# A change to a kernel

A Trainium2 kernel in raw Bass for eight cores. Each change is traced through the code before it is run; then its result is given, and at the end why.

## The inputs

From the reference program:

~~~python
kernel_name = 'mk_seq_postln_d1_jaxref_4096_dffe32'
def setup_inputs(seed: int = 0):
    np.random.seed(seed)
    _w = jnp.asarray
    def _L0_attn_setup():
        import jax, jax.numpy as jnp
        import numpy as np
        EMB_DIM = 4096
        N_HEADS = 32
        QKV_DIM = EMB_DIM // N_HEADS
        B, S = (4, 4096)
        key = jax.random.key(seed)
        ks = jax.random.split(key, 7)
        std = 1.0 / np.sqrt(EMB_DIM)
        x = jax.random.normal(ks[0], (B, S, EMB_DIM), dtype=jnp.float32)
        Wq = jax.random.normal(ks[1], (EMB_DIM, QKV_DIM, N_HEADS), dtype=jnp.float32) * std
        bq = jnp.zeros((QKV_DIM, N_HEADS), dtype=jnp.float32)
        Wk = jax.random.normal(ks[2], (EMB_DIM, QKV_DIM, 1), dtype=jnp.float32) * std
        bk = jnp.zeros((QKV_DIM, 1), dtype=jnp.float32)
        Wv = jax.random.normal(ks[3], (EMB_DIM, QKV_DIM, 1), dtype=jnp.float32) * std
        bv = jnp.zeros((QKV_DIM, 1), dtype=jnp.float32)
        return {'x': x, 'Wq': Wq, 'bq': bq, 'Wk': Wk, 'bk': bk, 'Wv': Wv, 'bv': bv}
    _L0_attn_in = _L0_attn_setup()
    def _L0_ffn_setup():
        import jax, jax.numpy as jnp
        import numpy as np
        SCALING = 32.0 / 16.0
        key = jax.random.key(seed)
        ks = jax.random.split(key, 7)
        B, T, D, O, R, E = (4, 2048, 4096, 4096, 16, 8)
        x = jax.random.normal(ks[0], (B, T, D), dtype=jnp.float32)
        base_W = jax.random.normal(ks[1], (O, D), dtype=jnp.float32) * D ** (-0.5)
        base_b = jax.random.normal(ks[2], (O,), dtype=jnp.float32) * 0.01
        router_W = jax.random.normal(ks[3], (2 * E - 1, D), dtype=jnp.float32) * D ** (-0.5)
        router_b = jax.random.normal(ks[4], (2 * E - 1,), dtype=jnp.float32) * 0.01
        A = jax.random.normal(ks[5], (E, R, D), dtype=jnp.float32) * D ** (-0.5)
        Bm = jax.random.normal(ks[6], (E, O, R), dtype=jnp.float32) * R ** (-0.5)
        assigned_idx = 0
        others = [i for i in range(E) if i != assigned_idx]
        expert_map = jnp.array([assigned_idx] * E + others, dtype=jnp.int32)
        return {'x': x, 'base_W': base_W, 'base_b': base_b, 'router_W': router_W, 'router_b': router_b, 'A': A, 'B': Bm, 'expert_map': expert_map}
    _L0_ffn_in = _L0_ffn_setup()
    _d = {
        "L0_attn_x": _L0_attn_in["x"],
        "L0_attn_Wq": _L0_attn_in["Wq"],
        "L0_attn_bq": _L0_attn_in["bq"],
        "L0_attn_Wk": _L0_attn_in["Wk"],
        "L0_attn_bk": _L0_attn_in["bk"],
        "L0_attn_Wv": _L0_attn_in["Wv"],
        "L0_attn_bv": _L0_attn_in["bv"],
        "L0_ffn_base_W": _L0_ffn_in["base_W"],
        "L0_ffn_base_b": _L0_ffn_in["base_b"],
        "L0_ffn_router_W": _L0_ffn_in["router_W"],
        "L0_ffn_router_b": _L0_ffn_in["router_b"],
        "L0_ffn_A": _L0_ffn_in["A"],
        "L0_ffn_B": _L0_ffn_in["B"],
        "L0_ffn_expert_map": _L0_ffn_in["expert_map"],
    }
    _x0 = _d["L0_attn_x"]
    _d["L0_attn_x"] = jax.random.normal(jax.random.fold_in(jax.random.key(seed), 1), (2, 8192, 4096), dtype=_x0.dtype)
    del _x0
    return _d
~~~

## The kernel

This version passes the check below. Parts that the changes do not touch are left out, as marked.

~~~python
from contextlib import ExitStack
import numpy as np
import ml_dtypes
import concourse.bass as bass
import concourse.mybir as mybir
from concourse.bass_utils import run_bass_kernel_spmd
F32 = mybir.dt.float32
BF16 = mybir.dt.bfloat16
I32 = mybir.dt.int32
AF = mybir.ActivationFunctionType
ALU = mybir.AluOpType
AX = mybir.AxisListType
NT = 2048
T = 16
NCH = 32
D = 4096
NHS = 16
HW = 256
SCALE_Q = 1.0 / float(np.sqrt(128.0))
EPS = 1e-5
NQP = 64
AHEAD = 7
SUMMED = 11
NSTEP = 8 * T
ZCOLS = 13 * HW
NJ = 6
def bf(a):
    return np.ascontiguousarray(a).astype(ml_dtypes.bfloat16)
class Sem:
    def __init__(self, nc, st, name):
        self.h = st.enter_context(nc.semaphore(name))
        self.n = 0
    def inc(self, instr, amount=1):
        instr.then_inc(self.h, amount)
        self.n += amount
        return self.n
class Ring:
    def __init__(self, nc, st, name, r):
        self.s = [Sem(nc, st, f"{name}{i}") for i in range(r)]
        self.r = r
        self.i = 0
    def issue(self, eng, out, in_):
        self.s[self.i % self.r].inc(eng.dma_start(out, in_), 16)
        self.i += 1
    def landed(self, eng, i):
        eng.wait_ge(self.s[i % self.r].h, 16 * (i // self.r + 1))
def ahead_order():
    order = [(0, 0), (0, 1), (1, 0), (1, 1)]
    for t in range(2, 12):
        order += [(0, t), (1, t)]
    assert len(order) == 24
    order += [(0, t) for t in range(12, 16)]
    order += [(1, t) for t in range(12, 16)]
    for h in range(2, AHEAD):
        order += [(h, t) for t in range(T)]
    return order
def gemm_mms(n):
    return 18 + n % 2
def beside_order():
    per = sum(gemm_mms(n) for n in range(NSTEP)) / NSTEP
    total = sum(gemm_mms(n) for n in range(NSTEP)) // NCH
    left = {h: list(range(T)) for h in range(AHEAD, 12)}
    order = []
    h = AHEAD
    for j in range(total):
        s0, s1 = j * NCH / per, (j + 1) * NCH / per
        raw = [t for t in left[h] if s1 <= 8 * (t + 1) + 1 and h < SUMMED]
        has = [t for t in left[h] if s0 >= 8 * (t + 1) + 6]
        t = max(raw) if raw else min(has)
        left[h].remove(t)
        order.append((h, t, not raw))
        if not left[h]:
            h += 1
    assert h == 11, h
    return order, left[11]
BESIDE, REST = beside_order()
JOBS = [("z", h, t, False) for h, t in ahead_order()]
NA = len(JOBS)
JOBS += [("z", h, t, o) for h, t, o in BESIDE]
NB = len(JOBS)
AFTER = [("z", 11, t, True) for t in REST[:4]]
AFTER += [("ar", None, 0, True), ("z", 11, REST[4], True), ("ar", None, 1, True),
          ("z", 11, REST[5], True), ("ar", None, 2, True), ("ar", None, 3, True)]
assert len(REST) == 6
for _t in range(T):
    AFTER.append(("d", 12, _t, True))
    if _t + 4 < T:
        AFTER.append(("ar", None, _t + 4, True))
JOBS += AFTER
NJOB = len(JOBS)
RAW = {(h, t): not o for kind, h, t, o in JOBS if kind == "z"}
FIRST, FINAL = {}, {}
RAWEND = {}
STORE = {}
BY_ACT, BY_DVE, BY_AR = {}, {}, {}
# ... lines 96 to 108 left out
NSTORE = len(STORE)
SLOT = {h: h % 2 for h in range(14)}
SLOT[14], SLOT[15] = 2, 0
TURN = {}
for _h in range(NHS):
    TURN[_h] = sum(1 for g in range(_h) if SLOT[g] == SLOT[_h])
START = np.concatenate([[0], np.cumsum([gemm_mms(n) for n in range(NSTEP)])]).tolist()
def done_step(k):
    e = (k - NA + 1) * NCH
    return next(n for n in range(NSTEP) if START[n + 1] >= e)
W_BEFORE = {2: 2, 3: 8, 4: 20, 5: 33, 6: 46}
V_AFTER = {7: 0, 15: 1, 28: 2, 31: 3}
NZA = 8
W_TILE = {h: (done_step(FINAL[h - 2]) + 2) // 8 + 1 for h in (9, 10, 11, 12)}
assert max(W_TILE.values()) < T, W_TILE
SUM_AT = {9: W_TILE[9] + 1, 10: W_TILE[10] + 1}
def row_home(t):
    return t if t < 6 else t - 6
SLOTS_U = (4, 9, 14, 19, 24, 29)
SLOTS_V = (10, 21)
PER = [0, 0, 7, 7, 7] + [8] * 9 + [3, 0]
assert sum(PER) == NJ * T
ROWS_AFTER = {0: [3], 1: [4], 2: [5], 3: [6], 4: [7], 5: [8], 6: [9, 10], 7: [11], 8: [12],
              9: [13], 10: [14], 11: [15]}
def build_program():
    nc = bass.Bass("TRN2", target_bir_lowering=False, dynamic_dma_scratch_size=4096)
    def dram(name, shape, dt=F32, kind="ExternalInput"):
        return nc.dram_tensor(name, shape, dt, kind=kind).ap()
# ... lines 137 to 162 left out
    iota_h = nc.inline_tensor(bf(np.tile(io.reshape(1, 120), (128, 1))), "c_iota")
    st = ExitStack()
    with st:
        st.enter_context(nc.allow_low_precision(reason="sums in float32, rounded once as stored"))
        mk = lambda name: Sem(nc, st, name)
        base0 = ((nc.sbuf_base + 31) // 32) * 32
        top = nc.sbuf_usable_end
        mem = {}
        def place(at, *what):
            for name, n, dt in what:
                sz = n * (2 if dt is BF16 else 4)
                mem[name] = nc.alloc_sbuf_tensor_at(name, [128, n], dt, offset=at)
                at += (sz + 31) // 32 * 32
            assert at <= top, (what[-1][0], at, top)
            return at
        at = place(base0, ("xT", T * D, BF16))
        wat = at
        at = place(at, ("w0", NCH * HW, BF16), ("w1", NCH * HW, BF16))
        at = place(at, ("wr", SUMMED * HW, BF16), ("std", T, F32), ("ep2", T, F32),
                   ("bn2", T * 54, F32), ("mv2", 2 * T, F32), ("ln2", T, F32), ("rs2", T, F32), ("nmn", T, F32),
                   ("nm2", T, F32))
        regQ = at
        at = place(regQ, ("qk", T * 256, BF16))
        place(regQ, *[(f"wqs{i}", 2048, BF16) for i in range(4)])
        regT = at
        at = place(regT + 8192, ("wqk", NCH * 258, BF16), ("wv", NCH * 128, BF16),
                   ("biasqk", 256, F32))
        regV = at
        at = place(regV, ("vT", NT, BF16))
        place(at, *[(f"za{i}", HW, BF16) for i in range(NZA)])
        at = place(at, *[(f"zo{i}", HW, BF16) for i in range(4)])
        b1 = place(regT, ("qe0", 2048, BF16), ("qe1", 2048, BF16), ("p0", 2048, BF16),
                   ("p1", 2048, BF16), ("dmask", 2048, BF16), ("vm0", 512, BF16),
                   ("vm1", 512, BF16), ("e0", 128, F32), ("ou0", 128, F32))
        wvat = regT + 8192 + NCH * 258 * 2
        assert b1 <= wvat
        b1 = place(wvat, *[(f"km{i}{x}", 128, BF16) for i in range(2) for x in range(2)],
                   ("qm0", 128, BF16), ("qm1", 128, BF16), ("nm", 128, BF16),
                   ("nmsw", 128, BF16), ("tq0", 128, BF16), ("tq1", 128, BF16))
        after_attention = b1
        place(b1, ("t1q", 128, F32))
        b1 = place(b1, ("e1", 128, F32), ("ou1", 128, F32), ("rc", 64, F32))
        place(b1, ("dmask0", 2048, BF16))
        b1 = place(b1, ("sq", 2048, BF16))
        assert b1 <= wvat + NCH * 128 * 2
        b1 = place(b1, ("onef", 128, F32), ("oneb", 128, BF16), ("sxb", 128, F32))
        assert b1 <= regV, (b1, regV)
        place(at, ("sr0", 512, BF16), ("sr1", 512, BF16), ("idm", 128, BF16), ("idf", 128, F32),
              ("sel", 6, F32), ("sxn", T, F32), ("var1", T, F32), ("lnv", T, F32),
              ("rst", T, F32), ("epsc", 1, F32), ("bvc", 1, F32), ("bqc", 1, F32),
              ("bqs", 32, F32), ("kmx", 1, F32), ("kmn", 1, F32))
        c1 = place(regT, ("btb", D, BF16), ("bb8", D, BF16))
        regC = c1
        c1 = place(regC, ("arw", NCH * 143, BF16))
        c1 = place(c1, ("ars0", 143, F32), ("ars1", 143, F32), ("ars2", 143, F32))
        assert c1 <= after_attention, (c1, after_attention)
        c2 = place(regV, ("rbb", 15, F32), ("iota", 120, BF16), ("emi", 15, I32), ("emf", 15, F32),
                   ("oh", 120, F32),
                   ("lg0", 15, F32), ("lg1", 15, F32), ("nmx0", 1, F32), ("nmx1", 1, F32),
                   ("er0", 15, F32), ("er1", 15, F32), ("sme0", 1, F32), ("sme1", 1, F32),
                   ("rcp", 1, F32), ("m8", 8, F32), ("rest", 15, F32), ("ps", 15, F32),
                   ("w8x", 120, F32), ("w8", 8, F32), ("hb0", 128, BF16), ("hb1", 128, BF16))
        assert c2 <= regV + 2 * NT, (c2, regV)
        place(regC, ("w2", NCH * HW, BF16))
        f1 = regC + NCH * HW * 2
        place(f1, ("tm0", 512, F32), ("tm1", 512, F32), *[(f"yo{i}", 512, F32) for i in range(3)])
        w2at = regC
        w12n = (w2at - (wat + NCH * HW * 2)) // 2 + NCH * HW
# ... lines 231 to 236 left out
        pS = [st.enter_context(nc.psum_tensor(f"pS{i}", [128, 1024], F32)).ap() for i in range(2)]
        pN = st.enter_context(nc.psum_tensor("pN", [128, 512], F32)).ap()
        pM = st.enter_context(nc.psum_tensor("pM", [128, 512], F32)).ap()
        pF = [st.enter_context(nc.psum_tensor(f"pF{i}", [128, 512], F32)).ap() for i in range(2)]
        pC = [pS[0][:, 0:512], pS[0][:, 512:1024], pS[1][:, 0:512], pS[1][:, 512:1024]]
        pV = [pN, pM]
        xT = m["xT"].rearrange("p (t c n) -> p t c n", t=T, c=NCH)
        W = [m[f"w{i}"].rearrange("p (c n) -> p c n", c=NCH) for i in range(3)]
        wqk = m["wqk"].rearrange("p (c n) -> p c n", c=NCH)
        wv = m["wv"].rearrange("p (c n) -> p c n", c=NCH)
        arw = m["arw"].rearrange("p (c n) -> p c n", c=NCH)
        qk = m["qk"].rearrange("p (t n) -> p t n", t=T)
        bn2 = m["bn2"].rearrange("p (t n) -> p t n", t=T)
        vT, WRt, idm, idf = m["vT"], m["wr"], m["idm"], m["idf"]
        QE = [m["qe0"], m["qe1"]]
        PB = [m["p0"], m["p1"]]
        KM = [[m["km00"], m["km01"]], [m["km10"], m["km11"]]]
        QM = [m["qm0"], m["qm1"]]
        low_, high_ = m["sel"][:, 0:1], m["sel"][:, 1:2]
        m4_ = [m["sel"][:, 2 + j:3 + j] for j in range(4)]
        def oT(t):
            return qk[:, t, 0:128]
        def hwT(t):
            return qk[:, t, 128:256]
        def slab(h, lo, hi):
            if h in (13, 14):
                return bass.AP(w12h, (h - 13) * (w12n - NCH * HW) + lo * HW,
                               [[w12n, 128], [HW, hi - lo], [1, HW]])
            return W[SLOT[h]][:, lo:hi, :]
        def w12(c):
            return bass.AP(w12h, c * HW, [[w12n, 128], [w12n - NCH * HW, 2], [1, HW]])
        s_id = mk("s_id"); s_idm = mk("s_idm"); s_bq = mk("s_bq"); s_bqr = mk("s_bqr"); s_bqp = mk("s_bqp")
        s_bqk = mk("s_bqk"); s_bv = mk("s_bv"); s_kv = mk("s_kv"); s_wv = mk("s_wv"); s_one = mk("s_one")
# ... lines 270 to 282 left out
        s_km = mk("s_km"); s_vm = mk("s_vm"); s_qx = mk("s_qx"); s_s = mk("s_s")
        s_ex = mk("s_ex"); s_nd = mk("s_nd"); s_xt = mk("s_xt"); s_tr = mk("s_tr")
        s_dv = mk("s_dv"); s_mn = mk("s_mn"); s_sx = mk("s_sx"); s_ot = mk("s_ot"); s_fold = mk("s_fold")
        s_sq = mk("s_sq"); s_vr = mk("s_vr"); s_vs = mk("s_vs"); s_lnv = mk("s_lnv")
        s_std = mk("s_std"); s_v = mk("s_v")
        s_ar = mk("s_ar"); s_bt = mk("s_bt"); s_c3 = mk("s_c3"); s_b8 = mk("s_b8")
# ... lines 289 to 295 left out
        def w_landed(eng, h, j):
            eng.wait_ge(s_w[SLOT[h]][j].h, 16 * (TURN[h] + 1))
        def evicted(eng, k):
            if k in BY_ACT:
                eng.wait_ge(s_ge.h, BY_ACT[k] + 1)
            elif k in BY_DVE:
                eng.wait_ge(s_gd.h, BY_DVE[k] + 1)
            else:
                eng.wait_ge(s_ga.h, BY_AR[k] + 1)
        def corr_jobs(t):
            return range(sum(PER[:t]), sum(PER[:t + 1]))
        with nc.Block() as blk:
            @blk.gpsimd
            def _(g):
                def load_w(h):
                    s = SLOT[h]
                    if h >= 2 and h != 14:
                        before = [x for x in range(h) if SLOT[x] == s][-1]
                        g.wait_ge(s_g.h, FINAL[before] + 1)
                        if before < SUMMED:
                            g.wait_ge(s_wr.h, 4 * (before + 1))
                    for j in range(4):
                        s_w[s][j].inc(g.dma_start(slab(h, 8 * j, 8 * j + 8),
                                                  wt_d[h, :, 8 * j:8 * j + 8, :]), 16)
# ... lines 320 to 346 left out
                def km(a):
                    if a >= 2:
                        g.wait_ge(s_s.h, 8 * (a - 1))
                    k_ = qk[:, a, 128:256]
                    s_km.inc(g.tensor_scalar(out=KM[a % 2][0], in0=k_, scalar1=low_, scalar2=high_,
                                             op0=ALU.mult, op1=ALU.add))
                    s_km.inc(g.tensor_scalar(out=KM[a % 2][1], in0=k_, scalar1=high_, scalar2=low_,
                                             op0=ALU.mult, op1=ALU.add))
# ... lines 355 to 368 left out
                def vm(H):
                    a, hf = H // 2, H % 2
                    if H >= 2:
                        g.wait_ge(s_nd.h, 4 * (H - 1))
                    dst = bass.AP(mem[f"vm{H % 2}"], 0, [[512, 128], [132, 4], [32, 4], [1, 4]])
                    src = vT[:, a * 128:a * 128 + 128].rearrange(
                        "p (g f s j) -> p f s g j", g=4, f=2, s=4)[:, hf]
                    s_vm.inc(g.tensor_copy(dst, src))
                vm(0)
                vm(1)
                for a in range(T):
# ... lines 380 to 382 left out
                    if a + 1 < T:
                        km(a + 1)
                        vm(2 * a + 2)
                        vm(2 * a + 3)
                g.wait_ge(s_nd.h, NSTEP)
                for half in range(2):
                    cs = slice(16 * half, 16 * half + 16)
# ... lines 390 to 409 left out
                def store_z(k):
                    kind, h, t, o = JOBS[k]
                    evicted(sy, k)
                    ring, zo = (r_za, f"za{k % NZA}") if k < NA else (r_z, f"zo{(STORE[k] - NA) % 4}")
                    ring.issue(sy, z_d[t * 128:t * 128 + 128, h * HW:h * HW + HW], m[zo])
# ... lines 415 to 442 left out
                def load_row(t):
                    if t < 6:
                        sy.wait_ge(s_vv.h, t + 1)
                    elif t < 12:
                        sy.wait_ge(s_y.h, 8 * (t - 6) + 8)
                    else:
                        sy.wait_ge(s_vv.h, t - 5)
                    r = slice(t * 128, t * 128 + 128)
                    s_row[t % 6][0].inc(sy.dma_start(rows[t][:, 0:1536], z_d[r, 0:1536]), 16)
                    s_row[t % 6][1].inc(sy.dma_start(rows[t][:, 1536:ZCOLS], z_d[r, 1536:ZCOLS]), 16)
# ... lines 453 to 479 left out
            def _(te):
                def mm(k, c):
                    kind, h, t, o = JOBS[k]
                    out = pF[k % 2]
                    if c == 0:
                        if k < 32 and t > 0:
                            te.wait_ge(s_x[t].h, 16)
                        if k >= 2:
                            evicted(te, k - 2)
                        if o:
                            te.wait_ge(s_fold.h, t + 1)
                        if kind == "ar" and t == 0:
                            te.wait_ge(s_ar.h, 32)
                    if k == 0 and c % 8 == 0:
                        te.wait_ge(s_x0[c // 8].h, 16)
                    if h is not None and k == FIRST[h]:
                        if c % 8 == 0:
                            w_landed(te, h, c // 8)
                        if c == 2 * h:
                            te.wait_ge(s_eye.h, h + 1)
                    if kind == "ar":
                        ins = te.matmul(out[:, 0:143], xT[:, t, c, :], arw[:, c, :],
                                        start=(c == 0), stop=(c == NCH - 1))
                        if c == NCH - 1:
                            s_g.inc(ins)
                        return
                    ins = te.matmul(out[:, 0:HW], xT[:, t, c, :], W[SLOT[h]][:, c, :],
                                    start=(c == 0), stop=(kind == "z" and c == NCH - 1))
                    if c < NCH - 1:
                        return
                    if kind == "d":
                        if t == 0:
                            te.wait_ge(s_bt.h, 16)
                        te.wait_ge(s_hte.h, t + 1)
                        ins = te.matmul(out[:, 0:HW], hwT(t), m["btb"][:, h * HW:h * HW + HW],
                                        start=False, stop=True)
                    s_g.inc(ins)
                def values(gq):
                    bank = pN if gq % 2 == 0 else pM
                    if gq == 0:
                        te.wait_ge(s_wv.h, 32)
                    if gq >= 2:
                        te.wait_ge(s_ve.h, gq - 1)
                    for c in range(NCH):
                        ins = te.matmul(bank.rearrange("p (t n) -> p t n", t=4), wv[:, c, :],
                                        xT[:, 4 * gq:4 * gq + 4, c, :],
                                        start=(c == 0), stop=(c == NCH - 1))
                    s_vq.inc(ins)
                for k in range(NA):
                    for c in range(NCH):
# ... lines 530 to 532 left out
                    if k == NA - 12:
                        te.wait_ge(s_bqr.h, 1)
                        te.wait_ge(s_id.h, 32)
                        te.wait_ge(s_ve.h, 4)
                        s_bqp.inc(te.matmul(pN[:, 0:128], m["biasqk"][:, 0:128], idf,
                                            start=True, stop=True))
                te.wait_ge(s_kv.h, 32)
                te.wait_ge(s_wqr.h, NQP)
                te.wait_ge(s_one.h, 1)
                for t in range(T):
                    if t >= 2:
                        te.wait_ge(s_qe.h, t - 1)
                    for c in range(NCH):
                        ins = te.matmul(pS[t % 2][:, 0:257], xT[:, t, c, :], wqk[:, c, 0:257],
                                        start=(c == 0), stop=(c == NCH - 1))
                    s_q.inc(ins)
                def scores(n):
                    a, hf, s = n // 8, (n // 4) % 2, n % 4
                    if s == 0:
                        te.wait_ge(s_km.h, 2 * a + 2)
                        te.wait_ge(s_qx.h, 2 * a + hf + 1)
                    if n >= 1:
                        te.wait_ge(s_ex.h, 2 * n)
                    else:
                        te.wait_ge(s_qe.h, T)
                    for g in range(4):
                        r = slice(32 * g, 32 * g + 32)
                        ins = te.matmul(pC[g], KM[a % 2][hf][r, :],
                                        QE[hf][r, s * 512:s * 512 + 512], start=True, stop=True)
                    s_s.inc(ins)
                def reduce_p(n):
                    H, s = n // 4, n % 4
                    te.wait_ge(s_ex.h, 2 * n + 2)
                    if s == 0:
                        te.wait_ge(s_vm.h, H + 1)
                        if H == 0:
                            te.wait_ge(s_pz.h, 6)
                            te.wait_ge(s_ve.h, 4)
                        else:
                            te.wait_ge(s_xt.h, H)
                    for g in range(4):
                        b = (s * 4 + g) * 32
                        ins = te.matmul(pN[32 * g:32 * g + 32, :], m[f"vm{H % 2}"][:, b:b + 32],
                                        PB[n % 2][:, g * 512:g * 512 + 512],
                                        start=(s == 0), stop=(s == 3))
                    s_nd.inc(ins)
                def turn_e(H):
                    te.wait_ge(s_xt.h, H + 1)
                    if H == 0:
                        te.wait_ge(s_id.h, 32)
                        te.wait_ge(s_ve.h, 4)
                    elif H % 2 == 0:
                        te.wait_ge(s_ot.h, H // 2)
                    elif H >= 3:
                        te.wait_ge(s_vs.h, H // 2)
                    else:
                        te.wait_ge(s_dv.h, 1)
                    s_tr.inc(te.transpose(pM[:, 0:128], m[f"e{H % 2}"], idf))
                def mean_o(a):
                    te.wait_ge(s_dv.h, 2 * a + 2)
                    te.wait_ge(s_sx.h, a + 1)
                    te.matmul(pM[:, 0:128], m["onef"], m[f"ou{a % 2}"], start=True, stop=False)
                    s_mn.inc(te.matmul(pM[:, 0:128], m["sxb"], idf, start=False, stop=True))
                def var_x(a, after):
                    te.wait_ge(s_sq.h, a + 1)
                    te.wait_ge(s_dv.h, after)
                    te.matmul(pM, m["oneb"], m["sr0"], start=True, stop=False)
                    s_vr.inc(te.matmul(pM, m["oneb"], m["sr1"], start=False, stop=True))
                def turn_h(t):
                    te.wait_ge(s_hw.h, t + 1)
                    if t >= 1:
                        te.wait_ge(s_hte.h, t)
                    else:
                        te.wait_ge(s_vs.h, T)
                    s_ht.inc(te.matmul(pM[:, 0:128], m[f"hb{t % 2}"], idm, start=True, stop=True))
                k, c = NA, 0
                for n in range(NSTEP):
                    a, i = n // 8, n % 8
                    scores(n)
                    if n >= 1 and n % 4 != 1:
                        reduce_p(n - 1)
                    for x in range(gemm_mms(n)):
                        if n % 4 == 1 and x == 8:
                            reduce_p(n - 1)
                        mm(k, c)
                        c += 1
                        if c == NCH:
                            k, c = k + 1, 0
                        if x == 9:
                            if i == 1 and a >= 1:
                                turn_e(2 * a - 1)
                            if i == 2 and a >= 1:
                                mean_o(a - 1)
                            if i == 5:
                                turn_e(2 * a)
                            if i == 0 and a >= 2:
                                var_x(a - 2, 2 * a - 1)
                assert k == NB and c == 0
                reduce_p(NSTEP - 1)
                for k in range(NB, NJOB):
                    kind, h, t, o = JOBS[k]
                    for c in range(NCH):
                        mm(k, c)
                        if k == NB and c == 8:
                            var_x(T - 2, 2 * T - 1)
                        if k == NB and c == 28:
                            turn_e(2 * T - 1)
                        if k == NB + 1 and c == 16:
                            mean_o(T - 1)
                        if k == NB + 5 and c == 24:
                            te.wait_ge(s_ot.h, T)
                            var_x(T - 1, 2 * T)
                        if k == FIRST[12] - 1 and c == 16:
                            turn_h(0)
                        if kind == "d" and t + 1 < T and c == 16:
                            turn_h(t + 1)
                def unit_u(t):
# ... lines 650 to 655 left out
                    for c in range(NCH):
                        if t == 0:
# ... lines 658 to 662 left out
                            if c == 28:
                                te.wait_ge(s_eye.h, 15)
                        te.matmul(out.rearrange("p (j n) -> p j n", j=2), xT[:, t, c, :], w12(c),
                                  start=(c == 0), stop=False)
                        if t >= 2 and c in SLOTS_U:
                            slot(t, SLOTS_U.index(c))
                    s_u.inc(te.matmul(out, hwT(t), m["btb"][:, 13 * HW:15 * HW],
                                      start=False, stop=True))
                def unit_v(t):
                    out = pV[t % 2][:, 0:HW]
# ... lines 673 to 678 left out
                    for c in range(NCH):
                        if t == 0:
                            if c % 8 == 0:
                                w_landed(te, 15, c // 8)
                            if c == 30:
                                te.wait_ge(s_eye.h, 16)
                        te.matmul(out, xT[:, t, c, :], W[0][:, c, :], start=(c == 0), stop=False)
                        if t >= 2 and c in SLOTS_V:
                            slot(t, len(SLOTS_U) + SLOTS_V.index(c))
                    s_vv.inc(te.matmul(out, hwT(t), m["btb"][:, 15 * HW:16 * HW],
                                       start=False, stop=True))
                def corr(i):
                    t, j = i // NJ, i % NJ
# ... lines 692 to 694 left out
                    else:
                        te.wait_ge(s_ex.h, 2 * NSTEP)
                    raw = [x for x in range(2) if RAW[(2 * j + x, t)]]
                    parts = [(0, 2, bool(raw))] if len(raw) != 1 else \
                        [(1 - raw[0], 2 - raw[0], False), (raw[0], raw[0] + 1, True)]
                    for x0, x1, fix in parts:
                        here = bank[:, x0 * HW:x1 * HW]
                        cols = slice(j * 512 + x0 * HW, j * 512 + x1 * HW)
                        ins = te.matmul(here, hwT(t), m["btb"][:, cols], start=True, stop=not fix)
                        if fix:
                            ins = te.matmul(here, oT(t), WRt[:, cols], start=False, stop=True)
                    s_c.inc(ins)
                def slot(t, q):
                    todo = corr_jobs(t)
                    if q < len(todo):
                        corr(todo[q])
# ... lines 711 to 719 left out
            def _(sc):
# ... lines 721 to 733 left out
                            r_z.landed(sc, i - 4)
                    s_ge.inc(sc.activation(zo, pF[k % 2][:, 0:HW], AF.Copy))
                def evict_v(gq):
                    if gq == 0:
                        sc.wait_ge(s_bv.h, 16)
                    sc.wait_ge(s_vq.h, gq + 1)
                    bank = pN if gq % 2 == 0 else pM
                    s_ve.inc(sc.activation(vT[:, gq * 512:gq * 512 + 512], bank, AF.Identity,
                                           bias=m["bvc"]))
                for k in range(NA):
                    evict_z(k)
                    if k in V_AFTER:
                        evict_v(V_AFTER[k])
                def expo(n):
                    sc.wait_ge(s_s.h, n + 1)
                    if n >= 2:
                        sc.wait_ge(s_nd.h, n - 1)
                    for x in range(2):
                        s_ex.inc(sc.activation(PB[n % 2][:, x * 1024:x * 1024 + 1024], pS[x],
                                               AF.Exp, scale=SCALE_Q))
                def deviation(a):
                    sc.wait_ge(s_vs.h, a + 1)
                    s_lnv.inc(sc.activation(m["lnv"][:, a:a + 1], m["var1"][:, a:a + 1], AF.Ln,
                                            bias=m["epsc"], scale=1.0 / D))
                    sc.wait_ge(s_lnv.h, a + 1)
                    s_std.inc(sc.activation(m["std"][:, a:a + 1], m["lnv"][:, a:a + 1], AF.Exp,
                                            scale=0.5))
                    s_std.inc(sc.activation(m["rst"][:, a:a + 1], m["lnv"][:, a:a + 1], AF.Exp,
                                            scale=-0.5))
                k = NA
                for n in range(NSTEP):
                    a, i = n // 8, n % 8
                    expo(n)
                    while k < NB and done_step(k) == n:
# ... lines 768 to 772 left out
                def router_exp(t):
                    sc.wait_ge(s_nmx.h, t + 1)
                    s_er.inc(sc.activation(m[f"er{t % 2}"], m[f"lg{t % 2}"], AF.Exp,
                                           bias=m[f"nmx{t % 2}"], accum_out=m[f"sme{t % 2}"]))
                def copy_h(t):
                    sc.wait_ge(s_ht.h, t + 1)
                    s_hte.inc(sc.activation(hwT(t), pM[:, 0:128], AF.Copy))
                deviation(T - 2)
                for k in range(NB, NJOB):
# ... lines 782 to 792 left out
                for t in range(T):
                    sc.wait_ge(s_mv.h, 2 * t + 2)
                    s_l2.inc(sc.activation(m["ln2"][:, t:t + 1], m["mv2"][:, 2 * t + 1:2 * t + 2],
                                           AF.Ln, bias=m["ep2"][:, t:t + 1]))
                    sc.wait_ge(s_l2.h, t + 1)
                    s_r2.inc(sc.activation(m["rs2"][:, t:t + 1], m["ln2"][:, t:t + 1], AF.Exp,
                                           scale=-0.5))
                    sc.wait_ge(s_r2.h, t + 1)
                    s_n2.inc(sc.activation(m["nm2"][:, t:t + 1], m["nmn"][:, t:t + 1], AF.Identity,
                                           scale=m["rs2"][:, t:t + 1]))
                    sc.wait_ge(s_n2.h, t + 1)
                    for q in range(8):
# ... lines 805 to 817 left out
                        s_y.inc(sc.activation(dst, rows[t][:, q * 512:q * 512 + 512], AF.Identity,
                                              bias=m["nm2"][:, t:t + 1],
                                              scale=m["rs2"][:, t:t + 1]))
            @blk.vector
            def _(v):
                def put(ins):
                    s_v.inc(ins)
                def own():
                    v.wait_ge(s_v.h, s_v.n)
                def eye(h):
                    w_landed(v, h, (2 * h) // 8)
                    if h == 0:
                        v.wait_ge(s_idm.h, 16)
                    if h in (13, 14):
                        at_ = bass.AP(w12h, (h - 13) * (w12n - NCH * HW) + 2 * h * HW,
                                      [[w12n, 128], [HW + 128, 2], [1, 128]])
                    else:
                        at_ = bass.AP(mem[f"w{SLOT[h]}"], 2 * h * HW,
                                      [[NCH * HW, 128], [HW + 128, 2], [1, 128]])
                    s_eye.inc(v.tensor_tensor(at_, at_, idm.unsqueeze(1).to_broadcast([128, 2, 128]),
                                              ALU.add))
                def sum_w(h, j):
                    if j == 0:
                        v.wait_ge(s_eye.h, h + 1)
                        for q in range(4):
                            w_landed(v, h, q)
                    src = W[SLOT[h]][:, :, 64 * j:64 * j + 64].rearrange("p c n -> p n c")
                    s_wr.inc(v.reduce_sum(WRt[:, h * HW + 64 * j:h * HW + 64 * j + 64], src,
                                          axis=AX.X))
# ... lines 847 to 872 left out
                    put(v.tensor_reduce(m["kmx"], k_, axis=AX.X, op=ALU.max, negate=True))
                    put(v.tensor_reduce(m["kmn"], k_, axis=AX.X, op=ALU.min, negate=True))
# ... lines 875 to 889 left out
                def expand(a, hf):
                    own()
                    if a == 1 and hf == 0:
                        v.wait_ge(s_c2.h, 32)
                    if a >= 1:
                        v.wait_ge(s_s.h, 8 * (a - 1) + 4 * hf + 4)
                    s_qx.inc(v.tensor_tensor(
                        QE[hf].rearrange("p (j d) -> p j d", j=16),
                        QM[hf].unsqueeze(1).to_broadcast([128, 16, 128]),
                        m["dmask" if a else "dmask0"].rearrange("p (j d) -> p j d", j=16),
                        ALU.mult))
                v.wait_ge(s_bqp.h, 1)
                put(v.tensor_copy(m["biasqk"][:, 0:128], pN[:, 0:128]))
                own()
                v.wait_ge(s_bqk.h, 16)
                v.wait_ge(s_id.h, 32)
                v.wait_ge(s_wqr.h, NQP)
                for t in range(T):
                    v.wait_ge(s_q.h, t + 1)
                    put(v.tensor_scalar(out=m["sxn"][:, t:t + 1], in0=pS[t % 2][:, 256:257],
                                        scalar1=-1.0 / D, scalar2=None, op0=ALU.mult))
                    s_qe.inc(v.tensor_tensor(qk[:, t, :], pS[t % 2][:, 0:256], m["biasqk"],
                                             ALU.add))
                    if t == 2:
                        eye(7)
# ... lines 915 to 930 left out
                def extract(H):
                    e = m[f"e{H % 2}"]
                    v.wait_ge(s_nd.h, 4 * H + 4)
                    put(v.tensor_scalar(out=e, in0=pN[:, 0:128], scalar1=m4_[0], scalar2=None,
                                        op0=ALU.mult))
                    for j in range(1, 4):
                        own()
                        ins = v.scalar_tensor_tensor(e, pN[:, j * 128:j * 128 + 128], m4_[j], e,
                                                     ALU.mult, ALU.add)
                        if j < 3:
                            put(ins)
                        else:
                            s_xt.inc(ins)
                def div(H):
                    a, hf = H // 2, H % 2
                    v.wait_ge(s_tr.h, H + 1)
                    both = pM[:, 0:128].rearrange("p (g c) -> p g c", g=4)
                    rc = m["rc"].rearrange("p (g c) -> p g c", g=4)
                    put(v.reciprocal(rc, both[:, :, 16:32]))
                    own()
                    ou = m[f"ou{a % 2}"].rearrange("p (g f c) -> p f g c", g=4, f=2)[:, hf]
                    s_dv.inc(v.tensor_tensor(ou, both[:, :, 0:16], rc, ALU.mult))
                    if hf == 0:
                        if a >= 1:
                            v.wait_ge(s_mn.h, a)
                        s_sx.inc(v.tensor_copy(m["sxb"],
                                               m["sxn"][:, a:a + 1].to_broadcast([128, 128])))
                def finish_o(a):
                    v.wait_ge(s_mn.h, a + 1)
                    s_ot.inc(v.tensor_tensor(oT(a), m[f"ou{a % 2}"], pM[:, 0:128], ALU.add))
                def fold(a):
                    v.wait_ge(s_ot.h, a + 1)
                    v.wait_ge(s_g.h, RAWEND[a] + 1)
                    s_fold.inc(v.tensor_tensor(xT[:, a, :, :], xT[:, a, :, :],
                                               oT(a).unsqueeze(1).to_broadcast([128, NCH, 128]),
                                               ALU.add))
                def squares(a):
                    v.wait_ge(s_fold.h, a + 1)
                    if a >= 1:
                        v.wait_ge(s_vs.h, a)
                    for half in range(2):
                        src = xT[:, a, 16 * half:16 * half + 16, :]
                        sq = m["sq"].rearrange("p (c n) -> p c n", c=16)
                        own()
                        put(v.tensor_tensor(sq, src, src, ALU.mult))
                        own()
                        put(v.tensor_tensor(m["sq"][:, 0:1024], m["sq"][:, 0:1024],
                                            m["sq"][:, 1024:2048], ALU.add))
                        own()
                        if a >= 1 and half == 0:
                            v.wait_ge(s_vr.h, a)
                        ins = v.tensor_tensor(m[f"sr{half}"], m["sq"][:, 0:512],
                                              m["sq"][:, 512:1024], ALU.add)
                        if half == 0:
                            put(ins)
                        else:
                            s_sq.inc(ins)
                    v.wait_ge(s_sq.h, a + 1)
                def variance(a):
                    v.wait_ge(s_vr.h, a + 1)
                    own()
                    s_vs.inc(v.scalar_tensor_tensor(
                        m["sq"][:, 0:512].rearrange("p (c n) -> p c n", c=4),
                        pM.rearrange("p (c n) -> p c n", c=4), 1.0,
                        idm.unsqueeze(1).to_broadcast([128, 4, 128]), ALU.mult, ALU.mult,
                        accum_out=m["var1"][:, a:a + 1]))
                    v.wait_ge(s_vs.h, a + 1)
                    put(v.tensor_scalar(out=m["ep2"][:, a:a + 1], in0=m["var1"][:, a:a + 1],
                                        scalar1=EPS / D, scalar2=EPS * EPS, op0=ALU.mult,
                                        op1=ALU.add))
                for a in range(T):
                    if a >= 1:
                        extract(2 * a - 1)
                    if a >= 2:
                        variance(a - 2)
                    if a >= 1:
                        expand(a, 1)
                    if a >= 1:
                        div(2 * a - 1)
                    if a + 1 < T:
                        prep(a + 1)
# ... lines 1012 to 1031 left out
                def gate_a(t):
                    k = next(x for x in BY_AR if JOBS[x][2] == t)
                    v.wait_ge(s_g.h, k + 1)
                    if t >= 2:
# ... lines 1036 to 1040 left out
                    put(v.scalar_tensor_tensor(m[f"lg{t % 2}"], ars[:, 128:143],
                                               m["rst"][:, t:t + 1], m["rbb"], ALU.mult, ALU.add))
                    own()
                    s_nmx.inc(v.reduce_max(m[f"nmx{t % 2}"], m[f"lg{t % 2}"], axis=AX.X,
                                           negate=True))
                def gate_b(t):
                    ars, er = m[f"ars{t % 3}"], m[f"er{t % 2}"]
                    v.wait_ge(s_er.h, t + 1)
                    own()
                    if t >= 1:
                        v.wait_ge(s_hw.h, t)
                    put(v.reciprocal(m["rcp"], m[f"sme{t % 2}"]))
                    put(v.max(m["m8"], er))
                    own()
                    put(v.match_replace(m["rest"], m["m8"], er, 0.0))
                    own()
                    put(v.tensor_tensor(m["ps"], er, m["rest"], ALU.subtract))
                    own()
                    put(v.tensor_tensor(m["w8x"].rearrange("p (e n) -> p e n", e=8),
                                        m["oh"].rearrange("p (e n) -> p e n", e=8),
                                        m["ps"].unsqueeze(1).to_broadcast([128, 8, 15]),
                                        ALU.mult))
                    own()
                    put(v.reduce_sum(m["w8"], m["w8x"].rearrange("p (e n) -> p e n", e=8),
                                     axis=AX.X))
# ... lines 1066 to 1117 left out
                def norm(t):
                    own()
                    s_mv.inc(v.bn_aggr(m["mv2"][:, 2 * t:2 * t + 2], bn2[:, t, :]))
                    v.wait_ge(s_mv.h, 2 * t + 1)
                    s_mv.inc(v.tensor_scalar(out=m["nmn"][:, t:t + 1], in0=m["mv2"][:, 2 * t:2 * t + 1],
                                             scalar1=-1.0, scalar2=None, op0=ALU.mult))
                def corr_a(i):
                    t, j = i // NJ, i % NJ
                    v.wait_ge(s_c.h, i + 1)
                    if i >= 2:
                        v.wait_ge(s_ca.h, i - 1)
                    s_ct.inc(v.scalar_tensor_tensor(m[f"tm{i % 2}"], m["bb8"][:, j * 512:j * 512 + 512],
                                                    m["std"][:, t:t + 1], pC[i % 4],
                                                    ALU.mult, ALU.add))
                def corr_b(i):
                    t, j = i // NJ, i % NJ
                    v.wait_ge(s_ca.h, i + 1)
                    put(v.bn_stats(bn2[:, t, 6 * j:6 * j + 6], rows[t][:, j * 512:j * 512 + 512]))
                def end_u(t):
                    v.wait_ge(s_u.h, t + 1)
                    dst = rows[t][:, 13 * HW:15 * HW]
                    s_ue.inc(v.scalar_tensor_tensor(dst, m["bb8"][:, 13 * HW:15 * HW],
                                                    m["std"][:, t:t + 1], pF[t % 2],
                                                    ALU.mult, ALU.add))
                    v.wait_ge(s_ue.h, t + 1)
                    put(v.bn_stats(bn2[:, t, 42:48], dst))
                def end_v(t):
                    v.wait_ge(s_vv.h, t + 1)
                    dst = rows[t][:, 15 * HW:16 * HW]
                    s_vve.inc(v.scalar_tensor_tensor(dst, m["bb8"][:, 15 * HW:16 * HW],
                                                     m["std"][:, t:t + 1], pV[t % 2][:, 0:HW],
                                                     ALU.mult, ALU.add))
                    v.wait_ge(s_vve.h, t + 1)
                    put(v.bn_stats(bn2[:, t, 48:54], dst))
                def home_free(t):
                    if t < 6:
                        v.wait_ge(s_vv.h, t + 1)
                    elif t < 12:
                        v.wait_ge(s_y.h, 8 * (t - 6) + 8)
                    else:
                        v.wait_ge(s_vv.h, t - 5)
# ... lines 1159 to 1225 left out
def kernel(**inputs):
    x, shared = _stage(inputs)
    nc = build_program()
    in_maps = []
    for c in range(8):
        xc = x[c * NT:(c + 1) * NT]
        xt = np.ascontiguousarray(xc.reshape(T, 128, 32, 128).transpose(0, 3, 2, 1))
        in_maps.append(dict(shared, xt=xt.reshape(T, 128, D)))
    res = run_bass_kernel_spmd(nc, in_maps, core_ids=list(range(8)))
    out = np.concatenate([np.asarray(res.results[c]["y"]) for c in range(8)], axis=0)
    out = out.reshape(16384, 32, 128).transpose(0, 2, 1)
    return np.ascontiguousarray(out).reshape(2, 8192, D).astype(np.float32)
~~~

## The check

Each version is built for the chip and then run in the instruction-level simulator with its race detector on. The run must end, and the outputs must be finite and agree with the reference within bounds. A version can fail by a data race, a semaphore race, a deadlock, NaN or inf, wrong values, a read of memory that it has not written, or a refusal by the build. The simulator fills memory that was never written with NaN and refuses most reads of bytes that still belong to an earlier tile.

## Change 1, to the kernel above

~~~diff
--- before.py
+++ after.py
@@ -54,16 +54,22 @@
     for h in range(2, AHEAD):
         order += [(h, t) for t in range(T)]
     return order
+STEP_MMS = (15, 20, 13, 22, 17, 20, 18, 23)
 def gemm_mms(n):
-    return 18 + n % 2
+    return STEP_MMS[n % 8]
 def beside_order():
-    per = sum(gemm_mms(n) for n in range(NSTEP)) / NSTEP
-    total = sum(gemm_mms(n) for n in range(NSTEP)) // NCH
+    starts = [0]
+    for n in range(NSTEP):
+        starts.append(starts[-1] + gemm_mms(n))
+    total = starts[-1] // NCH
+    def at(mms):
+        n = next((x for x in range(NSTEP) if starts[x + 1] > mms), NSTEP - 1)
+        return n + (mms - starts[n]) / gemm_mms(n)
     left = {h: list(range(T)) for h in range(AHEAD, 12)}
     order = []
     h = AHEAD
     for j in range(total):
-        s0, s1 = j * NCH / per, (j + 1) * NCH / per
+        s0, s1 = at(j * NCH), at((j + 1) * NCH)
         raw = [t for t in left[h] if s1 <= 8 * (t + 1) + 1 and h < SUMMED]
         has = [t for t in left[h] if s0 >= 8 * (t + 1) + 6]
         t = max(raw) if raw else min(has)
@@ -179,8 +185,9 @@
         wat = at
         at = place(at, ("w0", NCH * HW, BF16), ("w1", NCH * HW, BF16))
         at = place(at, ("wr", SUMMED * HW, BF16), ("std", T, F32), ("ep2", T, F32),
-                   ("bn2", T * 54, F32), ("mv2", 2 * T, F32), ("ln2", T, F32), ("rs2", T, F32), ("nmn", T, F32),
-                   ("nm2", T, F32))
+                   ("p2", 2048, BF16))
+        place(at - 4096, ("bn2", T * 54, F32), ("mv2", 2 * T, F32), ("ln2", T, F32),
+              ("rs2", T, F32), ("nmn", T, F32), ("nm2", T, F32))
         regQ = at
         at = place(regQ, ("qk", T * 256, BF16))
         place(regQ, *[(f"wqs{i}", 2048, BF16) for i in range(4)])
@@ -207,7 +214,7 @@
         assert b1 <= wvat + NCH * 128 * 2
         b1 = place(b1, ("onef", 128, F32), ("oneb", 128, BF16), ("sxb", 128, F32))
         assert b1 <= regV, (b1, regV)
-        place(at, ("sr0", 512, BF16), ("sr1", 512, BF16), ("idm", 128, BF16), ("idf", 128, F32),
+        place(at, ("sr0", 512, BF16), ("sr1", 256, BF16), ("idm", 128, BF16), ("idf", 128, F32),
               ("sel", 6, F32), ("sxn", T, F32), ("var1", T, F32), ("lnv", T, F32),
               ("rst", T, F32), ("epsc", 1, F32), ("bvc", 1, F32), ("bqc", 1, F32),
               ("bqs", 32, F32), ("kmx", 1, F32), ("kmn", 1, F32))
@@ -249,7 +256,7 @@
         bn2 = m["bn2"].rearrange("p (t n) -> p t n", t=T)
         vT, WRt, idm, idf = m["vT"], m["wr"], m["idm"], m["idf"]
         QE = [m["qe0"], m["qe1"]]
-        PB = [m["p0"], m["p1"]]
+        PB = [m["p0"], m["p1"], m["p2"]]
         KM = [[m["km00"], m["km01"]], [m["km10"], m["km11"]]]
         QM = [m["qm0"], m["qm1"]]
         low_, high_ = m["sel"][:, 0:1], m["sel"][:, 1:2]
@@ -573,7 +580,7 @@
                     for g in range(4):
                         b = (s * 4 + g) * 32
                         ins = te.matmul(pN[32 * g:32 * g + 32, :], m[f"vm{H % 2}"][:, b:b + 32],
-                                        PB[n % 2][:, g * 512:g * 512 + 512],
+                                        PB[n % 3][:, g * 512:g * 512 + 512],
                                         start=(s == 0), stop=(s == 3))
                     s_nd.inc(ins)
                 def turn_e(H):
@@ -596,8 +603,10 @@
                 def var_x(a, after):
                     te.wait_ge(s_sq.h, a + 1)
                     te.wait_ge(s_dv.h, after)
-                    te.matmul(pM, m["oneb"], m["sr0"], start=True, stop=False)
-                    s_vr.inc(te.matmul(pM, m["oneb"], m["sr1"], start=False, stop=True))
+                    te.matmul(pM[:, 0:1], m["sr1"][:, 0:128], m["oneb"][:, 0:1],
+                              start=True, stop=False)
+                    s_vr.inc(te.matmul(pM[:, 0:1], m["sr1"][:, 128:256], m["oneb"][:, 0:1],
+                                       start=False, stop=True))
                 def turn_h(t):
                     te.wait_ge(s_hw.h, t + 1)
                     if t >= 1:
@@ -609,11 +618,10 @@
                 for n in range(NSTEP):
                     a, i = n // 8, n % 8
                     scores(n)
-                    if n >= 1 and n % 4 != 1:
+                    if n >= 2 and n % 2 == 0:
+                        reduce_p(n - 2)
                         reduce_p(n - 1)
                     for x in range(gemm_mms(n)):
-                        if n % 4 == 1 and x == 8:
-                            reduce_p(n - 1)
                         mm(k, c)
                         c += 1
                         if c == NCH:
@@ -628,6 +636,7 @@
                             if i == 0 and a >= 2:
                                 var_x(a - 2, 2 * a - 1)
                 assert k == NB and c == 0
+                reduce_p(NSTEP - 2)
                 reduce_p(NSTEP - 1)
                 for k in range(NB, NJOB):
                     kind, h, t, o = JOBS[k]
@@ -746,10 +755,10 @@
                         evict_v(V_AFTER[k])
                 def expo(n):
                     sc.wait_ge(s_s.h, n + 1)
-                    if n >= 2:
-                        sc.wait_ge(s_nd.h, n - 1)
+                    if n >= 3:
+                        sc.wait_ge(s_nd.h, n - 2)
                     for x in range(2):
-                        s_ex.inc(sc.activation(PB[n % 2][:, x * 1024:x * 1024 + 1024], pS[x],
+                        s_ex.inc(sc.activation(PB[n % 3][:, x * 1024:x * 1024 + 1024], pS[x],
                                                AF.Exp, scale=SCALE_Q))
                 def deviation(a):
                     sc.wait_ge(s_vs.h, a + 1)
@@ -968,32 +977,31 @@
                     v.wait_ge(s_fold.h, a + 1)
                     if a >= 1:
                         v.wait_ge(s_vs.h, a)
-                    for half in range(2):
-                        src = xT[:, a, 16 * half:16 * half + 16, :]
-                        sq = m["sq"].rearrange("p (c n) -> p c n", c=16)
+                    sq, half = m["sq"], m["sr0"]
+                    for i in range(2):
+                        src = xT[:, a, 16 * i:16 * i + 16, :]
                         own()
-                        put(v.tensor_tensor(sq, src, src, ALU.mult))
+                        put(v.tensor_tensor(sq.rearrange("p (c n) -> p c n", c=16), src, src,
+                                            ALU.mult))
                         own()
-                        put(v.tensor_tensor(m["sq"][:, 0:1024], m["sq"][:, 0:1024],
-                                            m["sq"][:, 1024:2048], ALU.add))
+                        put(v.tensor_tensor(sq[:, 0:1024], sq[:, 0:1024], sq[:, 1024:2048],
+                                            ALU.add))
                         own()
-                        if a >= 1 and half == 0:
-                            v.wait_ge(s_vr.h, a)
-                        ins = v.tensor_tensor(m[f"sr{half}"], m["sq"][:, 0:512],
-                                              m["sq"][:, 512:1024], ALU.add)
-                        if half == 0:
-                            put(ins)
+                        if i == 0:
+                            put(v.tensor_tensor(half, sq[:, 0:512], sq[:, 512:1024], ALU.add))
                         else:
-                            s_sq.inc(ins)
+                            put(v.tensor_tensor(sq[:, 0:512], sq[:, 0:512], sq[:, 512:1024],
+                                                ALU.add))
+                    own()
+                    put(v.tensor_tensor(half, half, sq[:, 0:512], ALU.add))
+                    own()
+                    if a >= 1:
+                        v.wait_ge(s_vr.h, a)
+                    s_sq.inc(v.tensor_tensor(m["sr1"], half[:, 0:256], half[:, 256:512], ALU.add))
                     v.wait_ge(s_sq.h, a + 1)
                 def variance(a):
                     v.wait_ge(s_vr.h, a + 1)
-                    own()
-                    s_vs.inc(v.scalar_tensor_tensor(
-                        m["sq"][:, 0:512].rearrange("p (c n) -> p c n", c=4),
-                        pM.rearrange("p (c n) -> p c n", c=4), 1.0,
-                        idm.unsqueeze(1).to_broadcast([128, 4, 128]), ALU.mult, ALU.mult,
-                        accum_out=m["var1"][:, a:a + 1]))
+                    s_vs.inc(v.tensor_copy(m["var1"][:, a:a + 1], pM[:, 0:1]))
                     v.wait_ge(s_vs.h, a + 1)
                     put(v.tensor_scalar(out=m["ep2"][:, a:a + 1], in0=m["var1"][:, a:a + 1],
                                         scalar1=EPS / D, scalar2=EPS * EPS, op0=ALU.mult,
~~~

### Trace

1. The hunks in order.
 - `gemm_mms` becomes an eight-entry table, and `beside_order` uses exact positions.
 - `p2` (4096 bytes) is added, and `bn2`, `mv2`, `ln2`, `rs2`, `nmn`, `nm2` are laid over it.
 - `sr1` shrinks from 512 to 256 BF16 inside the `place(at, ("sr0", ...` list.
 - `PB` has three entries, indexed `n % 3` in `reduce_p` and `expo`.
 - `var_x` writes `pM[:, 0:1]` with `sr1` as stationary.
 - The `reduce_p` calls come in pairs at even n, and two follow the loop.
 - `expo` waits `n - 2` from n=3.
 - `squares` folds into `sr0`, then `sr1`. `variance` is a copy, and its `own()` is gone.

2. Does the job order survive? The table sums to 15+20+13+22+17+20+18+23 = 148, as 4*18+4*19 did, so total = 16*148/32 = 74. The raw test is 32(j+1) <= 148(t+1)+15 and the has test is 32j >= 148(t+1)+107.
 - h=7: raw t=15..2 (j=0..13), then t=0,1 at j=14,15 with 448 >= 255.
 - h=8: raw t=15..5 (j=16..26), then 0..4; at j=27, 864 >= 255.
 - h=9: raw t=15..8, then 0..7.
 - h=10: raw t=15..11, then 0..10.
 - h=11: t=0..9 at j=64..73, leaving six.

 With the old bounds 18.5 and 111 the same picks come out. `assert h == 11` and `len(REST) == 6` hold.

3. `W_TILE`: FINAL[7] ends at 512 = 3*148+68, under 70, step 27, giving 4. FINAL[8] gives step 55 and 8. FINAL[9]: 1536 = 10*148+56, step 83, giving 11. FINAL[10]: 2048 = 13*148+124, under 125, step 110, giving 15, which is below T. Every step has at least 13 matmuls, so `x == 9` is always met.

4. Can the paired reductions deadlock? `scores(n)` needs `s_ex >= 2n`, hence `expo(n-1)`, hence `s_nd >= n-3`. At n=4, step 2 has reduced 0 and 1, so s_nd=2 against 1. At n=5, step 4 has made s_nd=4 against 2. At n=127, step 126 has made s_nd=126 against 124. The tail reduces 126 and 127. For head H, `reduce_p(4H)` runs at step 4H+2 and waits `s_xt >= H`; `extract(H-1)` needs s_nd=4H, reached at step 4H. `turn_e(2a-1)` at step 8a+1 and `turn_e(2a)` at 8a+5 find their counts. `vm(2a+1)` needs 8a, reached at step 8a, and is wanted at 8a+6. No cycle on printed lines.

5. Is slot n%3 free? `PB[n % 3]` was last read by `reduce_p(n-3)`, which makes s_nd = n-2, exactly the new wait. For n=2, `p2` is fresh.

6. `p2` against `bn2` and its neighbours: 3456+128+4*64 = 3840 <= 4096. The last `p2` read is `reduce_p(125)`. `extract(31)` on VectorE waits s_nd >= 128, and `corr_b` follows `s_ca`, which depends on `s_c` from later PE matmuls; the Trainium skill says matmuls complete in program order. Closed by `v.wait_ge(s_nd.h, 4 * H + 4)`.

7. Squares: `sr0` is now touched by VectorE alone, each step fenced by `own()`. `sr1` is rewritten after `v.wait_ge(s_vr.h, a)`. The [128,128] stationary times a [128,1] ones column gives the token sum on the token's partition, which is what `tensor_copy` takes. The removed `own()` guarded the old write to `sq`, which is gone. `turn_e` still waits `s_vs` before reusing `pM`. Operands are legal bf16 in SBUF with fp32 PSUM out. Extra bf16 roundings are small against a sum of 4096 squares.

8. Layout around `sr1`: what shares those bytes? Count from regT. regV = 8192 + 16512 + 8192 + 1024 = 33920. `vT` takes 4096, so `at` = 38016. Then `place(at, *[(f"za{i}", ...) for i in range(NZA)])` does not assign `at`, so za0..za7 fill 38016 to 42112 and za7 is 41600 to 42112. Next `at = place(at, *[(f"zo{i}", ...)` starts again at 38016 and ends at 40064. The list starting with `sr0` begins at 40064.

9. Before: `sr0` 40064–41088, `sr1` 41088–42112, `idm` from 42112. The eight za buffers ended exactly where `idm` began. After: `sr1` is 41088–41600, `idm` 41600–41856, `idf` 41856–42368. So `idm` is the first half of za7, and za7's second half covers the first 256 bytes of each partition of `idf`. The +256 shift of regT moves both alike. Are both live together? It must be followed.

10. `store_z` uses `za{k % NZA}` for k < NA, so za7 is filled at k=7, 15, 23, 31, ... `eye(h)` reads `idm` for every h, and the PE reads `idf` at k == NA-12 = 100 and in `turn_e`. `idm` is awaited only at h == 0, so it is loaded once early.

11. Order of the accesses. FINAL[0] is job 27 ((0,15)). `load_w(2)` waits `s_g >= 28`, then the DMA lands, then VectorE does `eye(2)`, reading `idm`. The PE waits `s_eye >= 3` only at FIRST[2] = 32. The eviction of job 31 into za7 needs only job 31 complete, earlier evictions and the ring slot. Nothing printed orders that write with the `eye(2)` read. `eye(3)` follows job 31's end and its signal is awaited on the PE only at FIRST[3] = 48, so the eviction of 39 is equally unordered with it. The `evict_z` body is partly unseen, but `for k in range(NA): evict_z(k)` stands on ScalarE and its shown wait concerns the store ring.

12. `idf` also: its load is seen awaited by PE and VectorE through `s_id >= 32`, first at k=100 on the PE. ScalarE's za7 write at k=7 has no printed wait on that load. Its issue point is left out. This may be a second unordered pair, DMA write against engine write.

13. Values suffer too: the eviction of 7 precedes job 9 on the PE, so by `eye(2)` the identity holds z data, and the weights, transposes and mean would be wrong. Nothing in `place` refuses overlap; it checks only `at <= top`, and overlays are deliberate here. Total space falls by 192.

14. Weighing: the schedule, three-slot probabilities and variance rework close. The shrunk `sr1` drags `idm` and `idf` under za7, live through the whole ahead phase. With the race detector on, the unordered za7 write against `idm` reads or the `idf` load should be reported before the final comparison would show wrong values. Forecast: a data race.

Verdict before the run: it fails with a data race (chance of passing: 3 in 100).

### Result

The version read memory that it had not written, or went out of bounds.

~~~text
RuntimeError: Attempt to read data for sbuf tensor idm_107 (id: 70) accessed memory that's potentially conflicting with
  - za7_72 (line 180, 
~~~

## Trying a fix

Steps 8 to 11 found this fault: `idm_107` is read while `za7_72` also holds its bytes, 41600 to 41856; the message is cut. The repair must restore 42112 without growing the total: `p2` already costs 256 bytes, so `var1`, `lnv` and `rst` fill freed bytes and three one-column scalars share a slot.

~~~diff
--- before.py
+++ after.py
@@ -215,8 +215,11 @@
         b1 = place(b1, ("onef", 128, F32), ("oneb", 128, BF16), ("sxb", 128, F32))
         assert b1 <= regV, (b1, regV)
-        place(at, ("sr0", 512, BF16), ("sr1", 256, BF16), ("idm", 128, BF16), ("idf", 128, F32),
-              ("sel", 6, F32), ("sxn", T, F32), ("var1", T, F32), ("lnv", T, F32),
-              ("rst", T, F32), ("epsc", 1, F32), ("bvc", 1, F32), ("bqc", 1, F32),
-              ("bqs", 32, F32), ("kmx", 1, F32), ("kmn", 1, F32))
+        za_end = at + (NZA - 4) * HW * 2
+        b2 = place(at, ("sr0", 512, BF16), ("sr1", 256, BF16), ("var1", T, F32),
+                   ("lnv", T, F32), ("rst", T, F32))
+        assert b2 <= za_end
+        place(za_end, ("idm", 128, BF16), ("idf", 128, F32),
+              ("sel", 6, F32), ("sxn", T, F32), ("bvc", 1, F32), ("bqc", 1, F32),
+              ("bqs", 32, F32), ("cols", 3, F32))
         c1 = place(regT, ("btb", D, BF16), ("bb8", D, BF16))
         regC = c1
@@ -255,4 +258,6 @@
         qk = m["qk"].rearrange("p (t n) -> p t n", t=T)
         bn2 = m["bn2"].rearrange("p (t n) -> p t n", t=T)
+        for i_, name_ in enumerate(("epsc", "kmx", "kmn")):
+            m[name_] = m["cols"][:, i_:i_ + 1]
         vT, WRt, idm, idf = m["vT"], m["wr"], m["idm"], m["idf"]
         QE = [m["qe0"], m["qe1"]]
~~~

`idm` starts at 42112, past `za7`, and `idf` follows it. The longer prefix adds 256 bytes; moving 192 and packing away 64 returns the total to the passing kernel's. `var1`, `lnv` and `rst` replace bytes of the old `sr1`, first used after the first squares, and `rst` should be dead before `yo2`. The risks are left-out lines: how `m` is built, an early write to a moved tensor, or a later reader of `rst`. Chance of passing: 76 in 100.

The patched version passed the check.

The run confirms the new places of `idm` and `idf` and the shared `cols` tile; the patched version was not run on a chip. The patch cures the overlap, adds no wait and gives up no part of the change. That `m` accepts the three new entries, and that `var1`, `lnv` and `rst` are written only after the last store from `za7`, rested on left-out lines; the run met no fault there. Neither hunk was tested alone.

## Why change 1 failed

The rule comes from the message and the check's text: most reads of bytes that hold another tile's data are refused. In the passing kernel `sr0` and `sr1`, 1024 bytes each, kept `idm` clear of `za7`: together they filled the 2048 bytes of `za4` to `za7` that lie past the `zo` tiles.

A chip would be harmed (not run): from `eye(2)` on, the code makes `eye` add z values into the weights instead of the identity.

The trace in hindsight. Steps 8 to 10 found the overlap with correct bytes; the error is step 14, "the unordered za7 write against `idm` reads or the `idf` load should be reported before the final comparison". It ranked a possible race above a certain read.

Step 11 considered only the evictions of jobs 31 and 39. Job 25 waits for the eviction of 23 through `evicted(te, k - 2)`, and `g.wait_ge(s_g.h, FINAL[before] + 1)` holds the load for `eye(2)` behind job 27. The evictions of 7, 15 and 23 into `za7` are thus ordered before `eye(2)`, with no race needed. Step 13 stated this ("by `eye(2)` the identity holds z data") but treated it as wrong values, although the check refuses most reads of another tile's bytes.

Step 12's second overlap, `idf` under `za7`, is also gone in the patched version. The races of steps 11 and 12 were never reported by a run.

To carry over. When a buffer shrinks inside a list of consecutive placements, recompute the offsets of everything after it against overlays whose `place` did not advance the cursor. If an ordered write has already replaced the bytes before a read, expect the stale read to be refused rather than a race.
